# A change to a kernel

A Trainium2 kernel in raw Bass. Each change is traced through the code before it is run; then its result is given, and at the end why.

## The inputs

From the reference program:

~~~python
kernel_name = 'mk_conv_attn_hybrid_d4_conv_nchw128_r2_2c6f0f'
~~~

The reference program's inputs, by name, type and shape:

~~~text
x: float32 [8, 64, 32, 32]
L0_conv_w_theta: float32 [32, 64]
L0_conv_w_phi: float32 [32, 64]
L0_conv_w_g: float32 [32, 64]
L0_conv_w_last: float32 [64, 32]
L1_conv_w_d: float32 [64, 64, 9]
L1_conv_b_d: float32 [64]
L1_conv_w_u: float32 [64, 64, 9]
L1_conv_b_u: float32 [64]
L1_conv_w_r: float32 [64, 64, 9]
L1_conv_b_r: float32 [64]
L1_conv_w_l: float32 [64, 64, 9]
L1_conv_b_l: float32 [64]
L2_attn_Wq: float32 [512, 64]
L2_attn_Wk: float32 [512, 64]
L2_attn_Wv: float32 [512, 64]
L2_attn_Wu: float32 [64, 512]
L2_attn_bu: float32 [64]
L2_ffn_sigma: float32 [16]
L2_ffn_phi: float32 [2048, 16]
L2_ffn_M_u: float32 [4, 3, 64, 64]
L2_ffn_M_phi_plus: float32 [4, 16, 64, 64]
L2_ffn_M_phi_minus: float32 [4, 16, 64, 64]
L2_ffn_log_weights: float32 [4]
L2_ffn_gumbel: float32 [4]
L3_attn_Wq: float32 [64, 64]
L3_attn_bq: float32 [64]
L3_attn_Wk: float32 [64, 64]
L3_attn_bk: float32 [64]
L3_attn_Wv: float32 [64, 64]
L3_attn_bv: float32 [64]
L3_attn_Wo: float32 [64, 64]
L3_attn_bo: float32 [64]
L3_ffn_gate_w: float32 [32, 64]
L3_ffn_gate_b: float32 [32]
L3_ffn_weight1: float32 [32, 65, 256]
L3_ffn_weight2: float32 [32, 257, 64]
~~~

## The kernel

This version passes the check below. Parts that the changes do not touch are left out, as marked.

~~~python
import numpy as np
from contextlib import ExitStack
import concourse.bass as bass
from concourse import mybir
from concourse.alu_op_type import AluOpType as ALU
F32 = mybir.dt.float32
BF16 = mybir.dt.bfloat16
F16 = mybir.dt.float16
ACT = mybir.ActivationFunctionType
AX = mybir.AxisListType
ds = bass.ds
B, C, H, W = 8, 64, 32, 32
T = H * W
P = 2 * C
G = B // 2
HALF = (slice(0, C), slice(C, P))
BANK = 512
# ... lines 18 to 25 left out
    def sb(name, shape, dt=F32):
        return ctx.enter_context(nc.sbuf_tensor(name, shape, dt))
    def pb(name, shape, dt=F32):
        return ctx.enter_context(nc.psum_tensor(name, shape, dt))
    def sem(name):
        return nc.alloc_semaphore(name=name)
    return sb, pb, sem
def setup_stage(nc, m, ins):
    WARM = 24
    with ExitStack() as ctx:
        sb, pb, sem = open_pools(nc, ctx)
        w_in, ident_ok, zeroed, const_ok, warm = sem("w_in"), sem("ident_ok"), sem("pads_zeroed"), sem("const_ok"), sem("warmed")
        warm_ps = pb("warm_ps", [P, P])
        with nc.Block() as block:
            def load_x(eng, p):
                for q in range(2):
                    eng.dma_start(m.x[HALF[p], 2 * q:2 * q + 2, :], ins["x"][4 * q + p:4 * q + 4:2].rearrange("g c h w -> c g (h w)")).then_inc(m.x_in[q], 16)
            @block.sync
            def _(sp):
                sp.dma_start(m.w_proj[2 * CB:3 * CB, :], ins["L0_conv_w_g"]).then_inc(w_in, 16)
                sp.dma_start(m.w_last[:, :], ins["L0_conv_w_last"]).then_inc(w_in, 16)
                load_x(sp, 0)
            @block.scalar
            def _(act):
                act.dma_start(m.w_proj[0:CB, :], ins["L0_conv_w_theta"]).then_inc(w_in, 16)
                act.dma_start(m.w_proj[CB:2 * CB, :], ins["L0_conv_w_phi"]).then_inc(w_in, 16)
# ... lines 52 to 54 left out
            def _(pe):
                pe.wait_ge(ident_ok, 1)
                for n in range(WARM):
                    mm = nc.tensor.matmul(warm_ps[:, :], m.ident[:, :], m.ident[:, :], start=True, stop=True)
                mm.then_inc(warm, 1)
            @block.gpsimd
            def _(pool):
                nc.gpsimd.memset(m.ident[:, :], 0.0).then_inc(zeroed, 1)
                nc.gpsimd.memset(m.average[:, :], 0.0).then_inc(zeroed, 1)
                pool.wait_ge(zeroed, 2)
                nc.gpsimd.affine_select(out=m.ident[:, :], in_=m.ident[:, :], compare_op=ALU.not_equal, fill=1.0,
                                        base=0, pattern=[[-1, P]], channel_multiplier=1).then_inc(ident_ok, 1)
                pool.wait_ge(ident_ok, 1)
                for p in range(2):
                    nc.gpsimd.memset(m.average[HALF[p], p * C:(p + 1) * C], 1.0 / C).then_inc(const_ok, 1)
            @block.vector
            def _(dve):
                nc.vector.memset(m.eps[:, :], 1e-5)
                for t in (m.lin_q[:, :], m.lin_kv[:, :, :], m.lin_o[:, :]):
                    nc.vector.memset(t, 0.0)
                dve.wait_ge(ident_ok, 1)
                dve.wait_ge(const_ok, 2)
                nc.vector.tensor_tensor(m.centre[:, :], m.ident[:, :], m.average[:, :], ALU.subtract)
                nc.vector.tensor_copy(m.ident_bf[:, :], m.ident[:, :])
CB = C // 2
QUAD = 4
NQ = B // QUAD
# ... lines 82 to 143 stand in the diff
                    pool.wait_ge(m.x_in[q], 32)
                for par in range(2):
                    for p in range(2):
                        nc.gpsimd.tensor_copy(
                            m.rows[HALF[par], :, p::2, PADP:PADP + PAIRS].rearrange("c h g q -> c g h q"),
                            m.x[HALF[p], :, :].rearrange("c g (h q a) -> c g h q a", h=H, a=2)[:, :, :, :, par]).then_inc(placed, 1)
                        pool.wait_ge(placed, 2 * par + p + 1)
# ... lines 151 to 405 stand in the diff
    FWD, BWD = LINES - 1, LINES - 2
    with ExitStack() as ctx:
        sb, pb, sem = open_pools(nc, ctx)
        conv = [pb(f"conv{tag}{k}", [P, BANK])[:, 0:B * PAIRS].rearrange("p (b q) -> p b q", q=PAIRS) for k in range(2)]
        running = [sb(f"running{tag}{k}", [P, B, ROWP]) for k in range(2)]
        added = [sb(f"added{tag}{k}", [P, B, PAIRS]) for k in range(2)]
        fetch_ok, line_ok, conv_ok, saved, padded = (sem(n + tag) for n in ("line_fetched", "line_ready", "conv_ready", "line_saved", "running_padded"))
        def inner(tile):
            return tile[:, :, PADP:PADP + PAIRS]
        def line_of(n):
            return n if n <= FWD else 2 * FWD - n
        def taps_of(n):
            return first if n <= FWD else first + 1
        with nc.Block() as block:
            @block.tensor
            def _(pe):
                if beside is not None:
                    beside.tensor_first(pe)
                for n in range(1, FWD + BWD + 1):
# ... lines 425 to 428 left out
                    nc.tensor.matmul(conv[odd][:, :, :], m.ident[:, :], added[odd][:, :, :], start=True, stop=False)
# ... lines 430 to 439 left out
            def _(dve):
# ... lines 441 to 446 left out
                for n in range(1, FWD + BWD + 1):
# ... lines 448 to 451 left out
                    nc.vector.scalar_tensor_tensor(out=inner(running[odd]), in0=conv[odd][:, :, :], scalar=m.conv_bias[:, wn:wn + 1],
                                                   in1=added[odd][:, :, :], op0=ALU.add, op1=ALU.max).then_inc(line_ok, 1)
# ... lines 454 to 456 left out
            def _(act):
                act.sem_inc(saved, 1)
                def fetch(n):
                    back, line = n > FWD, line_of(n)
                    (lines.refetch if back else lines.fetch)(nc.scalar.copy, added[n % 2][:, :, :], line // 2, line % 2).then_inc(fetch_ok, 1)
# ... lines 462 to 487 left out
class ColumnLines:
    def __init__(self, m):
        self.rows, self.cols, self.x = m.rows, m.cols, m.x
# ... lines 491 to 497 left out
    def fetch(self, copy, dst, pair, par):
        for hp in range(2):
            last = copy(dst[HALF[hp], :, :], self.column(pair, par, hp))
# ... lines 501 to 505 left out
    def store(self, copy, line, pair, par):
        for hp in range(2):
            for p in range(2):
                last = copy(self.token(pair, par, hp, p), line[HALF[hp], p::2, :])
# ... lines 510 to 529 left out
def layernorm_stage(nc, m, out_piece, tag, extra=None, by_token=None):
    N = G * T // BANK
    TP = BANK // P
    AHEAD = 3
    with ExitStack() as ctx:
        sb, pb, sem = open_pools(nc, ctx)
        square = [sb(f"square{tag}{k}", [P, 2 * TP, C]) for k in range(2)]
        var, dev, inv = (sb(f"{n}{tag}", [P, N, 2 * TP]) for n in ("var", "dev", "inv"))
# ... lines 538 to 540 left out
        cen_ok, sq_ok, var_ok, dev_ok, inv_ok, scaled_ok, back_ok, out_ok = (sem(n + tag) for n in (
# ... lines 542 to 598 left out
CHUNK = 128
SUB = 16
NW = CHUNK // SUB
KEYS = WINDOW + SUB
# ... lines 603 to 606 left out
PER_UNIT = BANK // CHUNK
EARLY = 6
def swap_copies(nc, m, pool, units, done, ready=None):
# ... lines 610 to 617 left out
    for u in units:
        if ready is not None:
            pool.wait_ge(ready, u + 1)
        some = slice(u * PER_UNIT, (u + 1) * PER_UNIT)
# ... lines 622 to 642 left out
def window_attention_stage(nc, m, phi_rows):
    NT = 2 * 2 * NW // 2
# ... lines 645 to 648 left out
    with ExitStack() as ctx:
        sb, pb, sem = open_pools(nc, ctx)
        queries = sb("queries", [P, 2, NW, HP, SUB])
        xt = [sb(f"win_xt{k}", [P, 4, P]) for k in range(RING)]
        before = sb("win_before", [WINDOW, P])
        shifted = sb("shifted", [P, NT, KEYS])
        probs = sb("win_probs", [P, NT, C])
        probs_t = sb("win_probs_t", [P, 2, 2, 2, P])
        heads_t = sb("win_heads_t", [P, 2, 2, 4, HP, SUB])
        rmax, rsum, rinv = (sb(n, [P, NT]) for n in ("win_max", "win_sum", "win_inv"))
# ... lines 659 to 662 left out
        o_ps = z_ps[:, 0, 0, 0:2, :, :].rearrange("p j h n -> p (j h n)")
# ... lines 664 to 676 left out
        with nc.Block() as block:
# ... lines 678 to 704 left out
            def _(pe):
# ... lines 706 to 713 left out
                def scores(i):
# ... lines 715 to 744 left out
                def output(i):
                    pe.wait_ge(zt_c, i + 1)
                    for n in range(HP):
                        for p in range(2):
                            mm = nc.tensor.matmul(o_ps[HALF[p], :], m.win_vo[:, n, :], heads_t[:, :, p, :, n, :],
                                                  start=(n == 0), stop=(n == HP - 1), skip_group_check=True)
                    mm.then_inc(o_ok, 1)
                def attend(i):
                    pe.wait_ge(pt_act, i + 1)
                    pe.wait_ge(pt_dve, i + 1)
                    pe.wait_ge(xt_in[i % RING], 16 * MOVES * (i // RING + 1))
                    if i:
                        pe.wait_ge(o_c, i)
                    for p in range(2):
                        for t in range(4):
                            for high in range(2):
                                rows = slice(high * C, high * C + KEYS)
                                for r in range(2):
                                    mm = nc.tensor.matmul(z_ps[HALF[r], high, p, t, :, :].rearrange("p h n -> p (h n)"), xt[i % RING][rows, t, p * C:(p + 1) * C],
                                                          probs_t[rows, r, p, t // 2, (t % 2) * C:(t % 2 + 1) * C], start=True, stop=True)
                    mm.then_inc(z_ok, 1)
# ... lines 766 to 781 left out
            def _(act):
# ... lines 783 to 795 left out
                def take_heads(i):
                    act.wait_ge(z_ok, i + 1)
                    if i:
                        act.wait_ge(o_ok, i)
                    flat = "p a i t h n -> p (a i t h n)"
                    nc.scalar.activation(heads_t[:, :, :, :, :, :].rearrange(flat), z_ps[:, :, :, :, :, :].rearrange(flat), ACT.Copy).then_inc(zt_c, 1)
# ... lines 802 to 814 left out
            def _(dve):
# ... lines 816 to 823 left out
                def shift(i):
# ... lines 825 to 827 left out
                    for r in range(2):
                        some = slice(r * NT // 2, (r + 1) * NT // 2)
# ... lines 830 to 840 left out
                def add(i):
                    dve.wait_ge(o_ok, i + 1)
                    x = m.x_flat[:, i * CHUNK:(i + 1) * CHUNK]
                    nc.vector.scalar_tensor_tensor(out=x, in0=o_ps, scalar=m.win_bias[:, 0:1], in1=x, op0=ALU.add, op1=ALU.add).then_inc(o_c, 1)
# ... lines 845 to 867 left out
SPAN = 2 * P
SPANS = T // SPAN
TILES = T // P
PIECES16 = 2
NEAR = 3 * SPAN
PHI_ROW = SPAN + 2 * NEAR
# ... lines 874 to 884 left out
def spectral_stage(nc, m):
    KP = FILTERS // 2
    SETS = SPANS + 1
    PARTS = ((0, 1), (2, 3), (4,))
    TURN_AT = (2, 4, 6)
    UNITS = G * KP * 2
    with ExitStack() as ctx:
        sb, pb, sem = open_pools(nc, ctx)
# ... lines 893 to 899 left out
        y_ps = [pb(f"sp_y{r}", [P, 2, SPAN]) for r in range(SPANS)]
        p_ps = pb("sp_p", [P, 2, SPAN])
        t_ps = pb("sp_t", [P, BANK])
        o_ps = pb("sp_o", [P, 2, 2, T // 4])
        (u_ok, apart_ok, ar_set, zero, ut_ok, ut_hi, ut_c, p_ok, p_c, ar_ok, mix_ok, o_c, first_ok) = (sem("st_" + n) for n in (
            "u", "apart", "taps_stacked", "zeroed", "ut", "ut_high", "ut_taken", "shared", "shared_taken", "ar_done", "mixed", "added", "first"))
        late_in = [sem(f"st_late_in{k}") for k in range(2)]
        y_ok = [sem(f"st_range{r}") for r in range(SPANS)]
        y_c = [sem(f"st_range_taken{r}") for r in range(SPANS)]
# ... lines 909 to 1115 left out
HEAD_DIM = C // HEADS
# ... lines 1117 to 1121 left out
    NH = P // HEAD_DIM
    UNITS = 2 * G
# ... lines 1124 to 1126 left out
        sb, pb, sem = open_pools(nc, ctx)
# ... lines 1128 to 1131 left out
        inv = sb("lin_inv", [P, TILES, NH])
        heads = sb("lin_heads", [P, TILES, P])
# ... lines 1134 to 1137 left out
        (kv_ok, kv_c, ke_ok, mn_ok, phi_ok, s_ok, s_c, ksum, q_ok, qe_ok, pq_ok, v_ok, d_ok, h_ok, t_ok, t_c, o_ok, o_c, ones_ok) = (
            sem("l_" + n) for n in ("kv", "kv_taken", "key_exp", "key_min", "phi_k", "sums", "sums_masked", "key_sums", "q", "q_exp", "phi_q", "heads",
                                    "den", "normed", "turned", "turned_taken", "out", "added", "ones"))
# ... lines 1141 to 1282 left out
EXPERTS = 32
# ... lines 1284 to 1289 left out
QUADS = B // 4
def expert_stage(nc, m, ins, out):
    with ExitStack() as ctx:
        sb, pb, sem = open_pools(nc, ctx)
# ... lines 1294 to 1296 left out
        probs = [sb(f"ex_probs{q}", [P, T]) for q in range(QUADS)]
# ... lines 1298 to 1304 left out
        made = sb("ex_made", [C, B, EXPERTS])
# ... lines 1306 to 1316 left out
        o_ok = [sem(f"e_out{h}") for h in range(2)]
        s_ca = sem("e_spread_act")
        (g_t, g_c, zeroed, l_ok, x_t, x_c, lg_ok, mx_ok, e_ok, step, keep_ok, k_t, k_c, p_ok, p_c, h_ok, h_c, ht_ok, ht_c, m_ok, m_c, s_t, s_c, o_c, done, b_c) = (
            sem("e_" + n) for n in ("gate_turned", "gate_taken", "zeroed", "logits", "x_turned", "x_taken", "lg", "max", "exp", "step", "kept", "kept_turned",
                                    "kept_taken", "pooled", "pooled_taken", "hidden", "gelu", "hidden_turned", "hidden_taken", "made", "made_taken", "spread_turned", "spread", "added", "stored", "b2"))
# ... lines 1322 to 1490 left out
    sb, pb, sem = open_pools(nc, ctx)
# ... lines 1492 to 1495 left out
    raw.phi = sb("phi_in", [P, T // P, FILTERS])
# ... lines 1497 to 1511 left out
    for dst, n in ((raw.wq, "Wq"), (raw.wk, "Wk"), (raw.wv, "Wv")):
# ... lines 1513 to 1534 left out
        for dst, n in ((m.plus, "M_phi_plus"), (m.minus, "M_phi_minus")):
# ... lines 1536 to 1538 left out
        sb, pb, sem = open_pools(nc, ctx)
# ... lines 1540 to 1545 left out
        self.both = sb("phi_both", [FILTERS, NEAR])
        self.size = sb("phi_size", [FILTERS, 4])
        self.ones, self.diag = sb("phi_ones", [FILTERS, P]), sb("phi_diag", [FILTERS, FILTERS])
        self.col = sb("pick_col", [P, 4])
        self.turned = pb("conv_turned", [P, SHIFTS, 2, C])
# ... lines 1551 to 1734 left out
        nc, both, phi_t, far = self.nc, self.both, self.phi_t, slice(SPAN + NEAR, PHI_ROW)
# ... lines 1736 to 1797 left out
        sb, pb, sem = open_pools(nc, whole)
# ... lines 1799 to 1801 left out
        m.ident, m.ident_bf = sb("ident", [P, P]), sb("ident_bf", [P, P], BF16)
# ... lines 1803 to 1811 left out
        m.x_in = [sem(f"x_in{q}") for q in range(2)]
# ... lines 1813 to 1816 left out
            m.rows, m.cols = sb("rows", [P, H, B, ROWP]), sb("cols", [P, W, B, ROWP])
            m.toeplitz, m.conv_bias = sb("toeplitz", [P, 4, SHIFTS, P]), sb("conv_bias", [P, 4])
            m.w_proj = sb("w_proj", [3 * CB, C])
            m.w_last = sb("w_last", [C, C // 2])
# ... lines 1821 to 1841 left out
                    m.pieces, m.swapped = sb("pieces", [P, CHUNKS, PIECE]), sb("pieces_swapped", [P, CHUNKS, PIECE])
# ... lines 1843 to 1872 left out
~~~

## The check

Each version is built for the chip and then run in the instruction-level simulator with its race detector on. The run must end, and the outputs must be finite and agree with the reference within bounds. A version can fail by a data race, a semaphore race, a deadlock, NaN or inf, wrong values, a read of memory that it has not written, or a refusal by the build. The simulator fills memory that was never written with NaN and refuses most reads of bytes that still belong to an earlier tile. The race detector takes semaphore waits and drains, with what follows from them, as order. Queue order serves between TensorE's matmuls and transposes, except in the row-tile case below; on another engine it does not order a compute instruction's write after an earlier compute instruction's read, whatever the distance. It also counts as data races, when nothing orders them, two engines on one PSUM bank and 32-partition quadrant, reads included; two matmuls from different row tiles of one tiling mode into one bank and quadrant; and two Pool instructions in which different Q7 cores both read or both write the same 16 partitions, the cores being counted from each operand's start partition. A wait on an engine's compute instruction covers its earlier compute instructions. Most reads of SBUF or PSUM bytes last written under another tensor's name are refused, padding included.

## Change 1, to the kernel above

~~~diff
--- before.py
+++ after.py
@@ -82,62 +82,88 @@
 def nonlocal_stage(nc, m, extra):
     NB = T // P
     NH = T // BANK
-    ROWS = NQ * NB * QUAD
-    PAIRED = ROWS // 2
-    UNITS = NQ * NH * NB
-    GROUPS_Y = NQ * NH
+    NW = NQ * NH
+    PER = NB // NH
+    UNITS = NW * NB
+    WIDE = 3 * CB
+    CUTS = 3
+    TINY_BOUND = 1e-15
+    ONE = 2.0 ** 15
+    def rows_pairs(w, h):
+        return [("rows", h, w, kk) for kk in range(PER)]
+    def made_pairs(h):
+        return [("theta", h, 0, 0), ("phi", h, 0, 0)]
+    lane = (made_pairs(0) + rows_pairs(0, 0) + made_pairs(1) + rows_pairs(0, 1)
+            + rows_pairs(1, 0) + made_pairs(2) + rows_pairs(1, 1) + made_pairs(3)
+            + rows_pairs(2, 2) + rows_pairs(2, 3) + rows_pairs(3, 2) + rows_pairs(3, 3))
+    last_of = [max(n for n, e in enumerate(lane) if e[0] == "rows" and e[2] == w) for w in range(NW)]
+    rows_before = [2 * sum(e[0] == "rows" for e in lane[:n]) for n in range(len(lane) + 1)]
+    made_before = [2 * n - rows_before[n] for n in range(len(lane) + 1)]
+    AHEAD = last_of[0] + 2
+    lane_end = [AHEAD]
+    for u in range(UNITS):
+        lane_end.append(min(len(lane), lane_end[-1] + (2 if u < NB and u % 2 == 0 else 1)))
+    ring_order = []
+    for u in range(UNITS):
+        w = u // NB
+        if u % NB == 0:
+            ring_order.append(("shift", w, 0))
+        ring_order += [("probs", u, 0), ("probs", u, 1)]
+        if u % NB == 1 and w:
+            ring_order += [("out", w - 1, 0), ("out", w - 1, 1)]
+        ring_order += [("probs", u, 2), ("probs", u, 3)]
+    ring_order += [("out", NW - 1, 0), ("out", NW - 1, 1)]
+    ring_at = {use: n for n, use in enumerate(ring_order)}
     with ExitStack() as ctx:
         sb, pb, sem = open_pools(nc, ctx)
         scratch = m.mix[:, :, :, :, :].rearrange("p k s a e -> p (k s a e)")
-        theta = [scratch[:, q * T:(q + 1) * T] for q in range(NQ)]
-        phi = [scratch[:, (NQ + q) * T:(NQ + q + 1) * T] for q in range(NQ)]
-        vt = scratch[:, 2 * NQ * T:2 * NQ * T + NB * B * CB].rearrange("p (k b c) -> p k b c", k=NB, b=B)
-        theta_b = sb("nl_theta_b", [P, NQ, T])
-        phi_b = sb("nl_phi_b", [P, NQ, BANK])
-        wide = theta_b[:, :, :].rearrange("p q (k i c) -> p q k i c", k=NB, i=QUAD)
-        proj = sb("nl_proj", [P, 3, 2, CB])
-        last = sb("nl_last", [P, QUAD, C])
+        vt = scratch[:, 0:NB * B * CB].rearrange("p (k b c) -> p k b c", k=NB, b=B)
+        theta, phi = (sb("nl_" + n, [P, B, T], F16) for n in ("theta", "phi"))
         spare = m.cols[:, :, :, :].rearrange("p w b r -> p (w b r)")
         probs_t = [spare[:, k * QUAD * BANK:(k + 1) * QUAD * BANK].rearrange("p (i n) -> p i n", i=QUAD) for k in range(2)]
         heads = [spare[:, (2 * QUAD + k) * BANK:(2 * QUAD + k + 1) * BANK] for k in range(2)]
-        spent = [sb(f"nl_spent{k}", [P, T], BF16) for k in range(2)]
-        nmax, rsum, rest = (sb("nl_" + n, [P, NQ, NB, QUAD]) for n in ("max", "sum", "rest"))
-        pieces = sb("nl_pieces", [P, NQ, NB, QUAD, CB], BF16)
-        shift_t = [sb(f"nl_shift_t{q}", [P, T], BF16) for q in range(NQ)]
-        ones = sb("nl_ones", [P, P], BF16)
-        scale_t = [sb(f"nl_scale_t{k}", [P, BANK]) for k in range(2)]
-        ps = [pb(f"nl_ps{k}", [P, T]) for k in range(4)]
-        ring = [ps[2], ps[0], ps[1]]
-        y_ps, o_ps = ps[3][:, 0:BANK], ps[3][:, BANK:T]
-        wt_ok, wt_c, lt_ok, lt_c, cleared, zeroed, placed = (sem("nl_" + n) for n in (
-            "proj_turned", "proj_taken", "last_turned", "last_taken", "cleared", "rows_zeroed", "x_placed"))
-        q_ok, q_act, q_dve, q_pool, v_ok, v_c = (sem("nl_" + n) for n in (
-            "projected", "taken_act", "taken_dve", "swapped_pool", "values", "values_taken"))
-        s_ok, mx_ok, ex_ok, cut_step, cut_ok, turn_ok, turn_c, wide_ok = (sem("nl_" + n) for n in (
-            "scores", "max", "exp", "cut_step", "shift_cut", "shift_turned", "shift_taken", "scale_wide"))
-        t_ok, p_ok, a_ok, y_c, o_ok, o_c = (sem("nl_" + n) for n in (
-            "scores_t", "probs_t", "attended", "heads_taken", "out", "out_taken"))
+        turned = sb("nl_turned", [P, 2 * CB])
+        proj = sb("nl_proj", [P, 2, WIDE])
+        proj_g = sb("nl_proj_g", [P, 2, CB])
+        last = sb("nl_last", [P, QUAD, C])
+        nmax, rest = (sb("nl_" + n, [P, NW, PER, QUAD]) for n in ("max", "rest"))
+        pieces = sb("nl_pieces", [P, NW, PER, QUAD, CB], F16)
+        ident16 = sb("nl_ident16", [P, P], F16)
+        ones = sb("nl_ones", [P, P])
+        diag_w, diag_x = sb("nl_diag_w", [P, WIDE]), sb("nl_diag_x", [P, P])
+        size_w, size_x, most, fac = sb("nl_size_w", [P, 1]), sb("nl_size_x", [P, 3]), sb("nl_most", [P, 4]), sb("nl_fac", [P, 5])
+        inv = sb("nl_inv", [P, BANK])
+        slot = [pb(f"nl_slot{k}", [P, T]) for k in range(2)]
+        ring_ps = pb("nl_ring", [P, T])
+        both_ps = pb("nl_heads", [P, T])
+        y_ps, sum_ps = both_ps[:, 0:BANK], both_ps[:, BANK:T]
+        wt_ok, wt_c, lt_ok, lt_c, cleared, const_ok, zeroed, placed, g_ok = (sem("nl_" + n) for n in (
+            "proj_turned", "proj_taken", "last_turned", "last_taken", "cleared", "ones_set", "rows_zeroed", "x_placed", "proj_g"))
+        size_step, diag_w_ok, diag_x_ok, big_w, big_x, scaled_ok, fac_ok = (sem("nl_" + n) for n in (
+            "size_step", "w_diag", "x_diag", "w_sizes", "x_sizes", "proj_scaled", "exp_scale"))
+        v_ok, v_c, q_ok, hi_ok, s_ok, slot_done = (sem("nl_" + n) for n in (
+            "values", "values_taken", "projected", "high_piece", "scores", "slot_done"))
+        cut_step, cut_ok, turn_ok, turn_c = (sem("nl_" + n) for n in ("cut_step", "shift_cut", "shift_turned", "shift_taken"))
+        t_ok, p_ok, a_ok, inv_ok, y_c, o_ok, o_c = (sem("nl_" + n) for n in (
+            "scores_t", "probs_t", "attended", "sums_inverted", "heads_taken", "out", "out_taken"))
         def rows_of(im):
             return slice(im * CB, (im + 1) * CB)
-        def slots(s):
-            n = s + 1 if s else 0
-            return ps[2 * (n % 2)], ps[2 * (n % 2) + 1]
-        TURN_AT = {2: 0, 6: 1}
-        SCALE_AT = 4
+        def ring(use):
+            k = ring_at[use] % 2
+            return ring_ps[:, k * BANK:(k + 1) * BANK]
+        def images(n):
+            return 2 * lane[n][1], 2 * lane[n][1] + 1
         with nc.Block() as block:
             @block.gpsimd
             def _(pool):
-                nc.gpsimd.memset(proj[:, :, :, :], 0.0).then_inc(cleared, 1)
+                nc.gpsimd.memset(proj_g[:, :, :], 0.0).then_inc(cleared, 1)
                 nc.gpsimd.memset(last[:, :, :], 0.0).then_inc(cleared, 1)
-                nc.gpsimd.memset(ones[:, :], 1.0).then_inc(cleared, 1)
-                nc.gpsimd.memset(pieces[:, :, :, :, :], 0.0).then_inc(cleared, 1)
-                pool.wait_ge(q_act, 3)
-                pool.wait_ge(q_dve, 5)
-                for g in range(2):
-                    nc.gpsimd.tensor_copy(theta_b[HALF[1 - g], 1, :], theta[1][HALF[g], :]).then_inc(q_pool, 1)
-                    pool.wait_ge(q_pool, 2 * g + 1)
-                    nc.gpsimd.tensor_copy(phi_b[HALF[1 - g], 1, :], phi[1][HALF[g], BANK:T]).then_inc(q_pool, 1)
-                    pool.wait_ge(q_pool, 2 * g + 2)
+                nc.gpsimd.memset(ones[:, :], 1.0).then_inc(const_ok, 1)
+                pool.wait_ge(const_ok, 1)
+                nc.gpsimd.memset(pieces[:, :, :, :, :], 0.0).then_inc(const_ok, 1)
+                pool.wait_ge(const_ok, 2)
+                nc.gpsimd.memset(phi[WIDE:WIDE + CUTS, :, :], ONE).then_inc(const_ok, 1)
+                pool.wait_ge(const_ok, 3)
                 nc.gpsimd.memset(m.rows[:, :, :, :], 0.0).then_inc(zeroed, 1)
                 pool.wait_ge(zeroed, 1)
                 for q in range(NQ):
@@ -151,255 +177,234 @@
             @block.tensor
             def _(pe):
                 for p in range(2):
-                    mm = nc.tensor.matmul(ps[2][HALF[p], 0:3 * CB], m.w_proj[:, :], m.ident[0:3 * CB, 0:3 * CB], start=True, stop=True)
+                    mm = nc.tensor.matmul(slot[1][HALF[p], 0:WIDE], m.w_proj[:, :], m.ident[0:WIDE, 0:WIDE], start=True, stop=True)
                 mm.then_inc(wt_ok, 1)
                 for im in range(QUAD):
-                    mm = nc.tensor.matmul(ps[3][rows_of(im), 0:C], m.w_last[:, :], m.ident[0:C, 0:C], start=True, stop=True)
+                    mm = nc.tensor.matmul(both_ps[rows_of(im), 0:C], m.w_last[:, :], m.ident[0:C, 0:C], start=True, stop=True)
                 mm.then_inc(lt_ok, 1)
-                pe.wait_ge(wt_c, 2)
-                def project(q):
-                    pe.wait_ge(m.x_in[q], 32)
-                    if q:
-                        pe.wait_ge(lt_c, QUAD)
-                    for kind in range(2):
+                def values(half):
+                    pe.wait_ge(m.x_in[half], 32)
+                    out = (ring_ps, both_ps)[half]
+                    for g in (2 * half, 2 * half + 1):
+                        for k in range(NB):
+                            mm = nc.tensor.matmul(out[:, (g % 2) * BANK + k * C:(g % 2) * BANK + (k + 1) * C], m.x[:, g, k * P:(k + 1) * P],
+                                                  proj_g[:, :, :].rearrange("p a k -> p (a k)"), start=True, stop=True)
+                    mm.then_inc(v_ok, 1)
+                def lane_pair(n):
+                    kind, h, w, kk = lane[n]
+                    if kind == "rows":
+                        k = (w % NH) * PER + kk
+                        for p, im in enumerate(images(n)):
+                            pe.wait_ge(slot_done, 2 * n + p - 1)
+                            for c in range(NH):
+                                mm = nc.tensor.matmul(slot[p][:, c * BANK:(c + 1) * BANK], theta[0:WIDE, im, k * P:(k + 1) * P],
+                                                      phi[0:WIDE, im, c * BANK:(c + 1) * BANK], start=True, stop=True)
+                            mm.then_inc(s_ok, 1)
+                    else:
+                        if n:
+                            pe.wait_ge(slot_done, 2 * n)
                         for c in range(NH):
-                            for g in range(2):
-                                mm = nc.tensor.matmul(ps[2 * q + kind][HALF[g], c * BANK:(c + 1) * BANK], proj[:, kind, :, :].rearrange("p a k -> p (a k)"),
-                                                      m.x[:, 2 * q + g, c * BANK:(c + 1) * BANK], start=True, stop=True)
-                        mm.then_inc(q_ok, 1)
-                def values():
-                    pe.wait_ge(q_act, 3)
-                    pe.wait_ge(q_dve, 5)
-                    for half in range(2):
-                        for g in (2 * half, 2 * half + 1):
-                            for k in range(NB):
-                                mm = nc.tensor.matmul(ps[2 + half][:, (g % 2) * BANK + k * C:(g % 2) * BANK + (k + 1) * C], m.x[:, g, k * P:(k + 1) * P],
-                                                      proj[:, 2, :, :].rearrange("p a k -> p (a k)"), start=True, stop=True)
-                        mm.then_inc(v_ok, 1)
-                def score(s):
-                    q, k, pair = s // (2 * NB), s // 2 % NB, s % 2
-                    if s == 0:
-                        pe.wait_ge(q_act, 2)
-                        pe.wait_ge(q_dve, 4)
-                    elif s == 1:
-                        pe.wait_ge(ex_ok, 2)
-                    elif s == 2:
-                        pe.wait_ge(v_c, 2)
-                    if s == PAIRED // 2:
-                        pe.wait_ge(q_pool, 4)
-                    for j, im in enumerate((2 * pair, 2 * pair + 1)):
-                        if s >= 3:
-                            pe.wait_ge(ex_ok, 2 * s - 3 + j)
-                        nc.tensor.matmul(slots(s)[j][:, 0:BANK], theta[q][rows_of(im), k * P:(k + 1) * P], phi[q][rows_of(im), 0:BANK], start=True, stop=True)
-                        far = rows_of((im + 2) % QUAD)
-                        nc.tensor.matmul(slots(s)[j][:, BANK:T], theta_b[far, q, k * P:(k + 1) * P], phi_b[far, q, :], start=True, stop=True).then_inc(s_ok, 1)
-                def turn_shift(q, c, out):
-                    for k in range(c * NB // NH, (c + 1) * NB // NH):
-                        mm = nc.tensor.matmul(out[:, k * P - c * BANK:(k + 1) * P - c * BANK], pieces[:, q, k, :, :].rearrange("p a c -> p (a c)"), m.ident_bf[:, :],
-                                              start=True, stop=True)
-                    return mm
-                def score_t(u):
-                    q, c, k = u // (NH * NB), u // NB % NH, u % NB
-                    out = [ring[(2 * u + im // 2) % 3][:, (im % 2) * BANK:(im % 2 + 1) * BANK] for im in range(QUAD)]
-                    def shifted(pair, start):
-                        for im in (2 * pair, 2 * pair + 1):
-                            some = slice(im * CB, im * CB + 3)
-                            mm = nc.tensor.matmul(out[im], ones[some, :], shift_t[q][some, c * BANK:(c + 1) * BANK], start=start, stop=not start)
-                        return mm
-                    if u == 0:
-                        pe.wait_ge(turn_c, 1)
-                        pe.wait_ge(ex_ok, ROWS - 3)
-                    elif u == 1:
-                        pe.wait_ge(ex_ok, ROWS)
-                    else:
-                        pe.wait_ge(p_ok, 2 * u - 2)
-                    if u == NH * NB:
-                        pe.wait_ge(turn_c, 3)
-                    shifted(0, True)
-                    if u == 0:
-                        pe.wait_ge(ex_ok, ROWS - 1)
-                    else:
-                        pe.wait_ge(p_ok, 2 * u - 1)
-                    for im in range(QUAD):
-                        mm = nc.tensor.matmul(out[im], phi[q][rows_of(im), k * P:(k + 1) * P], theta[q][rows_of(im), c * BANK:(c + 1) * BANK],
-                                              start=(im >= 2), stop=(im < 2))
-                        if im == 1:
-                            mm.then_inc(t_ok, 1)
-                    shifted(1, False).then_inc(t_ok, 1)
+                            for p in range(2):
+                                mm = nc.tensor.matmul(slot[p][0:WIDE, c * BANK:(c + 1) * BANK], proj[HALF[p], int(kind == "phi"), :],
+                                                      m.x[HALF[p], h, c * BANK:(c + 1) * BANK], start=True, stop=True)
+                                if c == NH - 1:
+                                    mm.then_inc(q_ok, 1)
+                def take_ring(use):
+                    n = ring_at[use]
+                    if n >= 2:
+                        kind, a, b = ring_order[n - 2]
+                        if kind == "probs":
+                            pe.wait_ge(p_ok, QUAD * a + b + 1)
+                        elif kind == "shift":
+                            pe.wait_ge(turn_c, QUAD * (a + 1))
+                        else:
+                            pe.wait_ge(o_c, 2 * a + b + 1)
+                    return ring(use)
+                def turn_shift(w):
+                    pe.wait_ge(cut_ok, w + 1)
+                    out = take_ring(("shift", w, 0))
+                    for kk in range(PER):
+                        mm = nc.tensor.matmul(out[:, kk * P:(kk + 1) * P], pieces[:, w, kk, :, :].rearrange("p i c -> p (i c)"), ident16[:, :], start=True, stop=True)
+                    mm.then_inc(turn_ok, 1)
+                def score_t(u, i):
+                    w, k = u // NB, u % NB
+                    im, c = (w // NH) * QUAD + i, w % NH
+                    out = take_ring(("probs", u, i))
+                    if k == 0:
+                        pe.wait_ge(turn_c, QUAD * w + i + 1)
+                    nc.tensor.matmul(out, phi[0:WIDE + CUTS, im, k * P:(k + 1) * P], theta[0:WIDE + CUTS, im, c * BANK:(c + 1) * BANK],
+                                     start=True, stop=True).then_inc(t_ok, 1)
                 def attend(u):
-                    q, k = u // (NH * NB), u % NB
-                    pe.wait_ge(p_ok, 2 * u + 2)
-                    if k == 0 and u:
-                        pe.wait_ge(y_c, u // NB)
-                    for im in range(QUAD):
-                        mm = nc.tensor.matmul(y_ps[rows_of(im), :], vt[:, k, q * QUAD + im, :], probs_t[u % 2][:, im, :], start=(k == 0), stop=(k == NB - 1))
+                    w, k = u // NB, u % NB
+                    q = w // NH
+                    pe.wait_ge(p_ok, QUAD * (u + 1))
+                    if k == 0 and w:
+                        pe.wait_ge(y_c, w)
+                    for i in range(QUAD):
+                        nc.tensor.matmul(y_ps[rows_of(i), :], vt[:, k, q * QUAD + i, :], probs_t[u % 2][:, i, :], start=(k == 0), stop=(k == NB - 1))
+                    for i in range(QUAD):
+                        mm = nc.tensor.matmul(sum_ps[rows_of(i), :], ones[:, 0:CB], probs_t[u % 2][:, i, :], start=(k == 0), stop=(k == NB - 1))
                     mm.then_inc(a_ok, 1)
-                uses = 0
-                def use_out():
-                    nonlocal uses
-                    if uses:
-                        pe.wait_ge(o_c, uses)
-                    uses += 1
                 def output(w, pair):
                     pe.wait_ge(y_c, w + 1)
-                    use_out()
+                    out = take_ring(("out", w, pair))
                     for im in (2 * pair, 2 * pair + 1):
                         for par in range(2):
-                            mm = nc.tensor.matmul(o_ps[HALF[par], (im % 2) * BANK // 2:(im % 2 + 1) * BANK // 2], last[:, im, :], heads[w % 2][:, par::2],
+                            mm = nc.tensor.matmul(out[HALF[par], (im % 2) * BANK // 2:(im % 2 + 1) * BANK // 2], last[:, im, :], heads[w % 2][:, par::2],
                                                   start=True, stop=True)
                     mm.then_inc(o_ok, 1)
-                def turn_scale(w):
-                    q, c = w // NH, w % NH
-                    pe.wait_ge(wide_ok, q + 1)
-                    use_out()
-                    for k in range(NB // NH):
-                        mm = nc.tensor.matmul(o_ps[:, k * P:(k + 1) * P], wide[:, q, c * NB // NH + k, :, :].rearrange("p i c -> p (i c)"), m.ident[:, :],
-                                              start=True, stop=True)
-                    mm.then_inc(o_ok, 1)
-                project(0)
-                project(1)
-                score(0)
-                values()
-                for s in range(1, PAIRED):
-                    score(s)
-                pe.wait_ge(cut_ok, 1)
-                pe.wait_ge(ex_ok, ROWS - 2)
-                turn_shift(0, 0, ps[3][:, 0:BANK])
-                turn_shift(0, 1, ps[3][:, BANK:T]).then_inc(turn_ok, 1)
-                score_t(0)
-                score_t(1)
+                pe.wait_ge(const_ok, 1)
+                pe.wait_ge(diag_w_ok, 1)
+                nc.tensor.matmul(slot[0][:, 0:WIDE], ones[0:WIDE, :], diag_w[0:WIDE, :], start=True, stop=True).then_inc(big_w, 1)
+                pe.wait_ge(g_ok, 2)
+                values(0)
+                pe.wait_ge(diag_x_ok, 1)
+                nc.tensor.matmul(slot[0][:, BANK:BANK + P], ones[:, :], diag_x[:, :], start=True, stop=True).then_inc(big_x, 1)
+                pe.wait_ge(lt_c, QUAD)
+                values(1)
+                pe.wait_ge(scaled_ok, 6)
+                for n in range(AHEAD):
+                    lane_pair(n)
+                pe.wait_ge(v_c, 2)
                 for u in range(UNITS):
-                    attend(u)
-                    if u + 2 < UNITS:
-                        score_t(u + 2)
-                    if u >= NB and u % NB < 2:
-                        output(u // NB - 1, u % NB)
-                    if u in TURN_AT:
-                        pe.wait_ge(cut_ok, 2)
-                        use_out()
-                        turn_shift(1, TURN_AT[u], o_ps).then_inc(o_ok, 1)
-                    if u % NB == SCALE_AT:
-                        turn_scale(u // NB)
-                output(GROUPS_Y - 1, 0)
-                output(GROUPS_Y - 1, 1)
+                    w = u // NB
+                    if u % NB == 0:
+                        turn_shift(w)
+                    score_t(u, 0)
+                    score_t(u, 1)
+                    if u:
+                        attend(u - 1)
+                    if u % NB == 1 and w:
+                        output(w - 1, 0)
+                        output(w - 1, 1)
+                    score_t(u, 2)
+                    score_t(u, 3)
+                    for n in range(lane_end[u], lane_end[u + 1]):
+                        lane_pair(n)
+                attend(UNITS - 1)
+                output(NW - 1, 0)
+                output(NW - 1, 1)
             @block.scalar
             def _(act):
                 act.wait_ge(lt_ok, 1)
-                act.wait_ge(cleared, 4)
+                act.wait_ge(cleared, 2)
                 for im in range(QUAD):
-                    nc.scalar.copy(last[rows_of(im), im, :], ps[3][rows_of(im), 0:C]).then_inc(lt_c, 1)
-                act.wait_ge(q_ok, 1)
-                nc.scalar.copy(theta[0], ps[0][:, :]).then_inc(q_act, 1)
-                act.wait_ge(q_act, 1)
-                nc.scalar.copy(theta_b[HALF[1], 0, :], theta[0][HALF[0], :]).then_inc(q_act, 1)
-                act.wait_ge(q_ok, 3)
-                nc.scalar.copy(theta[1], ps[2][:, :]).then_inc(q_act, 1)
-                for n in range(ROWS):
-                    s, j = n // 2, n % 2
-                    q, k, im = n // (NB * QUAD), n // QUAD % NB, n % QUAD
-                    if n == 2:
-                        act.wait_ge(v_ok, 1)
-                        nc.scalar.copy(vt[:, :, 0:QUAD, :].rearrange("p k (g a) c -> p k g (a c)", g=2), ps[2][:, :].rearrange("p (g k c) -> p k g c", g=2, k=NB)).then_inc(v_c, 1)
-                    act.wait_ge(mx_ok, n + 1)
-                    if n >= 2:
-                        act.wait_ge(ex_ok, n - 1)
-                    nc.scalar.activation(spent[j][:, :], slots(s)[j][:, :], ACT.Exp, bias=nmax[:, q, k, im:im + 1],
-                                         accum_out=rsum[:, q, k, im:im + 1]).then_inc(ex_ok, 1)
-                for j in range(2 * UNITS):
-                    u, pair = j // 2, j % 2
-                    act.wait_ge(t_ok, j + 1)
-                    if u >= 2 and pair == 0:
-                        act.wait_ge(a_ok, u - 1)
-                    nc.scalar.activation(probs_t[u % 2][:, 2 * pair:2 * pair + 2, :].rearrange("p a n -> p (a n)"), ring[j % 3][:, :], ACT.Exp).then_inc(p_ok, 1)
+                    nc.scalar.copy(last[rows_of(im), im, :], both_ps[rows_of(im), 0:C]).then_inc(lt_c, 1)
+                for half in range(2):
+                    act.wait_ge(v_ok, half + 1)
+                    nc.scalar.copy(vt[:, :, QUAD * half:QUAD * (half + 1), :].rearrange("p k (g a) c -> p k g (a c)", g=2),
+                                   (ring_ps, both_ps)[half][:, :].rearrange("p (g k c) -> p k g c", g=2, k=NB)).then_inc(v_c, 1)
+                def high_pieces(n):
+                    if lane[n][0] != "rows":
+                        into = theta if lane[n][0] == "theta" else phi
+                        for p, im in enumerate(images(n)):
+                            act.wait_ge(q_ok, made_before[n] + p + 1)
+                            nc.scalar.copy(into[0:WIDE, im, :], slot[p][0:WIDE, :]).then_inc(hi_ok, 1)
+                for n in range(AHEAD):
+                    high_pieces(n)
+                act.wait_ge(fac_ok, 1)
+                for u in range(UNITS):
+                    w = u // NB
+                    if u % NB == 0:
+                        act.wait_ge(turn_ok, w + 1)
+                        out = ring(("shift", w, 0))
+                        c = w % NH
+                        for i in range(QUAD):
+                            nc.scalar.copy(theta[WIDE:WIDE + CUTS, (w // NH) * QUAD + i, c * BANK:(c + 1) * BANK], out[i * CB:i * CB + CUTS, :]).then_inc(turn_c, 1)
+                    for i in range(QUAD):
+                        act.wait_ge(t_ok, QUAD * u + i + 1)
+                        if u >= 2 and i == 0:
+                            act.wait_ge(a_ok, u - 1)
+                        nc.scalar.activation(probs_t[u % 2][:, i, :], ring(("probs", u, i)), ACT.Exp, scale=fac[:, 4:5]).then_inc(p_ok, 1)
+                    for n in range(lane_end[u], lane_end[u + 1]):
+                        high_pieces(n)
             @block.vector
             def _(dve):
+                steps = 0
+                def step(made):
+                    nonlocal steps
+                    made.then_inc(size_step, 1)
+                    steps += 1
+                    dve.wait_ge(size_step, steps)
+                step(nc.vector.tensor_reduce(size_w[0:WIDE, :], m.w_proj[:, :], axis=AX.X, op=ALU.max, apply_absolute_value=True))
+                nc.vector.tensor_scalar(diag_w[0:WIDE, :], m.ident[0:WIDE, 0:WIDE], size_w[0:WIDE, 0:1], None, ALU.mult).then_inc(diag_w_ok, 1)
                 dve.wait_ge(wt_ok, 1)
-                dve.wait_ge(cleared, 4)
+                dve.wait_ge(cleared, 1)
                 for p in range(2):
-                    nc.vector.tensor_copy(proj[HALF[p], :, p, :], ps[2][HALF[p], 0:3 * CB].rearrange("p (n k) -> p n k", n=3)).then_inc(wt_c, 1)
-                dve.wait_ge(q_ok, 2)
-                nc.vector.tensor_copy(phi[0], ps[1][:, :]).then_inc(q_dve, 1)
-                dve.wait_ge(q_act, 1)
-                nc.vector.tensor_copy(theta_b[HALF[0], 0, :], theta[0][HALF[1], :]).then_inc(q_dve, 1)
-                dve.wait_ge(q_dve, 1)
-                for g in range(2):
-                    nc.vector.tensor_copy(phi_b[HALF[1 - g], 0, :], phi[0][HALF[g], BANK:T]).then_inc(q_dve, 1)
-                dve.wait_ge(q_ok, 4)
-                nc.vector.tensor_copy(phi[1], ps[3][:, :]).then_inc(q_dve, 1)
-                def cut(q):
-                    steps = 3 * q
-                    nc.vector.tensor_copy(pieces[:, q, :, :, 0], nmax[:, q, :, :]).then_inc(cut_step, 1)
-                    dve.wait_ge(cut_step, steps + 1)
-                    nc.vector.tensor_tensor(rest[:, q, :, :], nmax[:, q, :, :], pieces[:, q, :, :, 0], ALU.subtract).then_inc(cut_step, 1)
-                    dve.wait_ge(cut_step, steps + 2)
-                    nc.vector.tensor_copy(pieces[:, q, :, :, 1], rest[:, q, :, :]).then_inc(cut_step, 1)
-                    dve.wait_ge(cut_step, steps + 3)
-                    nc.vector.tensor_tensor(pieces[:, q, :, :, 2], rest[:, q, :, :], pieces[:, q, :, :, 1], ALU.subtract).then_inc(cut_ok, 1)
-                def scale(q):
-                    inv = rest[:, q, :, :]
-                    nc.vector.reciprocal(inv, rsum[:, q, :, :]).then_inc(cut_step, 1)
-                    dve.wait_ge(cut_step, 3 * NQ + q + 1)
-                    nc.vector.tensor_copy(wide[:, q, :, :, :].rearrange("p k i c -> p (k i) c"),
-                                          inv.rearrange("p k i -> p (k i)").to_broadcast([P, NB * QUAD, CB])).then_inc(wide_ok, 1)
-                for n in range(ROWS):
-                    s, j = n // 2, n % 2
-                    q, k, im = n // (NB * QUAD), n // QUAD % NB, n % QUAD
-                    if n == 2:
-                        dve.wait_ge(v_ok, 2)
-                        nc.vector.tensor_copy(vt[:, :, QUAD:B, :].rearrange("p k (g a) c -> p k g (a c)", g=2), ps[3][:, :].rearrange("p (g k c) -> p k g c", g=2, k=NB)).then_inc(v_c, 1)
-                    dve.wait_ge(s_ok, n + 1)
-                    nc.vector.tensor_reduce(nmax[:, q, k, im:im + 1], slots(s)[j][:, :], axis=AX.X, op=ALU.max, negate=True).then_inc(mx_ok, 1)
-                    if n == ROWS // NQ + 1:
-                        dve.wait_ge(mx_ok, ROWS // NQ)
-                        cut(0)
-                dve.wait_ge(turn_ok, 1)
-                nc.vector.tensor_copy(shift_t[0][:, :], ps[3][:, :]).then_inc(turn_c, 1)
-                dve.wait_ge(mx_ok, ROWS)
-                cut(1)
-                dve.wait_ge(cut_ok, 2)
-                dve.wait_ge(ex_ok, ROWS)
-                scale(0)
-                scale(1)
-                uses = 0
-                def use_out():
-                    nonlocal uses
-                    uses += 1
-                    dve.wait_ge(o_ok, uses)
-                def take_shift(c):
-                    use_out()
-                    nc.vector.tensor_copy(shift_t[1][:, c * BANK:(c + 1) * BANK], o_ps).then_inc(turn_c, 1)
-                    dve.wait_ge(turn_c, c + 2)
-                    dve.sem_inc(o_c, 1)
-                def take_scale(w):
-                    use_out()
-                    nc.vector.tensor_copy(scale_t[w % 2][:, :], o_ps).then_inc(o_c, 1)
+                    nc.vector.tensor_copy(proj_g[HALF[p], p, :], slot[1][HALF[p], 2 * CB:3 * CB]).then_inc(g_ok, 1)
+                nc.vector.tensor_copy(turned[:, :], slot[1][:, 0:2 * CB]).then_inc(wt_c, 1)
+                nc.vector.tensor_copy(ident16[:, :], m.ident[:, :]).then_inc(wt_c, 1)
+                for q in range(NQ):
+                    dve.wait_ge(m.x_in[q], 32)
+                    step(nc.vector.tensor_reduce(size_x[:, q:q + 1], m.x[:, 2 * q:2 * q + 2, :].rearrange("p g n -> p (g n)"), axis=AX.X, op=ALU.max, apply_absolute_value=True))
+                step(nc.vector.tensor_tensor(size_x[:, 2:3], size_x[:, 0:1], size_x[:, 1:2], ALU.max))
+                nc.vector.tensor_scalar(diag_x[:, :], m.ident[:, :], size_x[:, 2:3], None, ALU.mult).then_inc(diag_x_ok, 1)
+                dve.wait_ge(big_w, 1)
+                step(nc.vector.tensor_reduce(most[:, 0:3], slot[0][:, 0:WIDE].rearrange("p (n k) -> p n k", n=3), axis=AX.X, op=ALU.max))
+                dve.wait_ge(big_x, 1)
+                step(nc.vector.tensor_reduce(most[:, 3:4], slot[0][:, BANK:BANK + P], axis=AX.X, op=ALU.max))
+                step(nc.vector.tensor_scalar(fac[:, 0:2], most[:, 0:2], most[:, 3:4], TINY_BOUND, ALU.mult, ALU.max))
+                step(nc.vector.reciprocal(fac[:, 2:4], fac[:, 0:2]))
+                dve.wait_ge(wt_c, 1)
+                for kind in range(2):
+                    for copy in range(3):
+                        nc.vector.tensor_scalar(proj[:, kind, copy * CB:(copy + 1) * CB], turned[:, kind * CB:(kind + 1) * CB], fac[:, 2 + kind:3 + kind], 64.0,
+                                                ALU.mult, ALU.mult).then_inc(scaled_ok, 1)
+                nc.vector.tensor_scalar(fac[:, 4:5], fac[:, 0:1], fac[:, 1:2], 2.0 ** -12, ALU.mult, ALU.mult).then_inc(fac_ok, 1)
+                def cut(w):
+                    own = 4 * w
+                    dve.wait_ge(slot_done, 2 * (last_of[w] + 1))
+                    nc.vector.tensor_scalar(rest[:, w, :, :], nmax[:, w, :, :], 1.0 / ONE, None, ALU.mult).then_inc(cut_step, 1)
+                    dve.wait_ge(cut_step, own + 1)
+                    nc.vector.tensor_copy(pieces[:, w, :, :, 0], rest[:, w, :, :]).then_inc(cut_step, 1)
+                    dve.wait_ge(cut_step, own + 2)
+                    nc.vector.tensor_tensor(rest[:, w, :, :], rest[:, w, :, :], pieces[:, w, :, :, 0], ALU.subtract).then_inc(cut_step, 1)
+                    dve.wait_ge(cut_step, own + 3)
+                    nc.vector.tensor_copy(pieces[:, w, :, :, 1], rest[:, w, :, :]).then_inc(cut_step, 1)
+                    dve.wait_ge(cut_step, own + 4)
+                    nc.vector.tensor_tensor(pieces[:, w, :, :, 2], rest[:, w, :, :], pieces[:, w, :, :, 1], ALU.subtract).then_inc(cut_ok, 1)
+                def lane_pair(n):
+                    kind, h, w, kk = lane[n]
+                    for p, im in enumerate(images(n)):
+                        if kind == "rows":
+                            dve.wait_ge(s_ok, rows_before[n] + p + 1)
+                            i = im % QUAD
+                            nc.vector.tensor_reduce(nmax[:, w, kk, i:i + 1], slot[p][:, :], axis=AX.X, op=ALU.max, negate=True).then_inc(slot_done, 1)
+                        else:
+                            dve.wait_ge(hi_ok, made_before[n] + p + 1)
+                            into, low = (theta, slice(CB, 2 * CB)) if kind == "theta" else (phi, slice(2 * CB, 3 * CB))
+                            nc.vector.tensor_tensor(into[low, im, :], slot[p][low, :], into[low, im, :], ALU.subtract).then_inc(slot_done, 1)
+                    if n in last_of:
+                        if n == last_of[0]:
+                            dve.wait_ge(const_ok, 3)
+                        cut(last_of.index(n))
                 def take_heads(w):
                     dve.wait_ge(a_ok, NB * (w + 1))
+                    nc.vector.reciprocal(inv[:, :], sum_ps).then_inc(inv_ok, 1)
+                    dve.wait_ge(inv_ok, w + 1)
                     if w >= 2:
-                        dve.wait_ge(o_ok, first_out[w - 2] + 1)
-                    dve.wait_ge(o_c, scale_use[w])
-                    nc.vector.tensor_tensor(heads[w % 2][:, :], y_ps, scale_t[w % 2][:, :], ALU.mult).then_inc(y_c, 1)
+                        dve.wait_ge(o_ok, 2 * (w - 1))
+                    nc.vector.tensor_tensor(heads[w % 2][:, :], y_ps, inv[:, :], ALU.mult).then_inc(y_c, 1)
                 def add(w, pair):
                     q, c = w // NH, w % NH
-                    use_out()
+                    dve.wait_ge(o_ok, 2 * w + pair + 1)
                     dst = m.rows[:, c * H // NH:(c + 1) * H // NH, QUAD * q + 2 * pair:QUAD * q + 2 * pair + 2, PADP:PADP + PAIRS]
-                    nc.vector.tensor_tensor(dst, o_ps.rearrange("p (b h q) -> p h b q", b=2, h=H // NH), dst, ALU.add).then_inc(o_c, 1)
-                dve.wait_ge(placed, 4)
-                scale_use, first_out = [], []
-                for w in range(GROUPS_Y):
-                    if w:
-                        first_out.append(uses + 1)
+                    nc.vector.tensor_tensor(dst, ring(("out", w, pair)).rearrange("p (b h q) -> p h b q", b=2, h=H // NH), dst, ALU.add).then_inc(o_c, 1)
+                for n in range(AHEAD):
+                    lane_pair(n)
+                for u in range(UNITS):
+                    w = u // NB
+                    if u % NB == 0 and w:
+                        take_heads(w - 1)
+                    if u % NB == 1 and w:
+                        dve.wait_ge(placed, 4)
                         add(w - 1, 0)
                         add(w - 1, 1)
-                    if w == 0:
-                        take_shift(0)
-                    take_scale(w)
-                    scale_use.append(uses)
-                    if w == 0:
-                        take_shift(1)
-                    take_heads(w)
-                add(GROUPS_Y - 1, 0)
-                add(GROUPS_Y - 1, 1)
+                    for n in range(lane_end[u], lane_end[u + 1]):
+                        lane_pair(n)
+                take_heads(NW - 1)
+                add(NW - 1, 0)
+                add(NW - 1, 1)
             extra(block)
 def conv_passes(nc, m, lines, first, tag, extra, beside=None):
     LINES = H
~~~

### Trace

1. Hunks.
- The first replaces `nonlocal_stage`'s constants with `lane`, `lane_end` and `ring_order`. It adds fp16 `theta`/`phi` [P, 8, 1024], the sizing buffers and `inv`. PSUM becomes `slot[0..1]`, `ring_ps` and `both_ps`, and some of the semaphores are new. The Pool memsets change.
- The second rewrites the PE, ACT and DVE streams: values, lane pairs, shift turning, transposed scores, attention with sums, and output.

2. Numbers: NB=8, NH=2, NW=4, PER=4, UNITS=32, WIDE=96. The lane is:
- 0 theta0, 1 phi0, 2-5 rows(w0,h0), 6-7 made 1
- 8-11 rows(w0,h1), 12-15 rows(w1,h0), 16-17 made 2
- 18-21 rows(w1,h1), 22-23 made 3
- 24-31 rows w2, 32-39 rows w3

`last_of`=[11,21,31,39] and AHEAD=13. `lane_end` reaches 25 at u=8, 33 at u=16 and 40 after u=22. Each window's last rows pair is therefore issued before its `turn_shift`.

3. Space. PSUM is four tensors of 4 KiB, exactly 16 KiB as before. In SBUF about 42.5 KiB replaces about 31 KiB. The whole total cannot be formed from the printed lines, so growth of about 11.5 KiB remains a small risk. Semaphores go from 27 to 33 here; the kernel's total is not printed either.

4. Pool. `memset(phi[96:99])` starts at partition 96, so its first core touches partitions that core 6 wrote in earlier memsets. `pool.wait_ge(const_ok, 2)` precedes it and `wait_ge(const_ok, 3)` follows it, which closes the cross-core case. DVE waits `const_ok` 3 before the first `cut`, so `pieces` is zeroed first. PE reads `phi[96:99]` only after `turn_c`, which follows `turn_ok`, `cut_ok` and DVE's wait on 3.

5. Sizing.
- `ones[0:96].T @ diag_w` puts row k's absolute maximum in column k on all partitions. The reduction by n=3 gives the theta, phi and g maxima. `diag_x` works the same way.
- Every dependent DVE step waits `size_step`, and `turned` is covered by `wt_c` 1. PE waits `scaled_ok` 6 before the lane, which also orders the reads of slot[0] and slot[1] and the write of `ident16`.
- Bank check: big_x writes bank 1 of slot[0] while DVE may read bank 0, so there is no collision.
- The `w_in` wait is in left-out lines of the earlier stage.

6. Arithmetic. `proj` carries 64/(wmax·xmax), so |theta'| is at most 64·64=4096, which fits fp16. Rows 0:32 are hi·hi, rows 32:64 are theta low × phi hi, and rows 64:96 are theta hi × phi low. The product descales by fac0·fac1/4096, which is `fac[:,4]`. The shift is `nmax`/32768, at most 32·4096²/32768=16384, also fitting fp16. Three pieces times ONE restore it, and subnormal loss is at most about 2^-9 in raw units before a tiny scale. The sum over keys comes from `ones[:, 0:CB]` with the same probabilities, so normalisation agrees.

7. Layout. `load_x` puts image 2g+p at half p, group g; `images(n)` gives 2h and 2h+1, read through `m.x[HALF[p], h]`. Rows use k=(w%2)·4+kk, `turn_shift` writes columns kk·128+p, and ACT copies them to block c=w%NH of theta rows 96:99. `score_t` reads that block. These agree.

8. Slot reuse.
- A rows pair waits `slot_done` 2n+p-1. At n=2, p=0 that is 3: theta of images 0 and 1, and phi of image 0. At p=1 it is 4. The previous use of slot p is count 2(n-1)+p+1, the same number.
- A made pair waits 2n, covering both slots. DVE's low-piece write waits `hi_ok`, so ACT's read and write are behind it.
- Do the two K=64 row tiles of a made pair meet in a bank? They write slot[0] and slot[1], which are disjoint. `q_ok` is incremented in issue order, and the Trainium skill's TensorE page states that matmuls complete in program order.

9. Ring.
- The order is shift0, probs(0,0..3), and so on. At u=9 it is probs(9,0),(9,1), out(0,0),(0,1), probs(9,2),(9,3). The PE code issues `score_t` 0 and 1, attend, output, then `score_t` 2 and 3: the same order.
- Two uses back, probs(9,2) waits `o_c` 1 and probs(9,3) waits `o_c` 2. The shift at u=8 waits `p_ok` 31, for probs(7,2). The first uses follow `v_c` 2. ACT and DVE therefore never share a bank with a PE write.

10. Could the streams deadlock?
- At u=8 PE needs `cut_ok` 2, and DVE handled pair 21 in its u=5 batch. DVE's `take_heads(0)` needs `a_ok` 8; attend(7) is issued at u=8 before lane pair 25, so pair 25 can wait for DVE.
- At u=9 attend(8) needs `p_ok` 36 and `y_c` 1, both reachable. `add(0,0)` needs `o_ok` 1 and `placed` 4, and `placed` depends only on `x_in`.
- At u=2 made pair 17 needs DVE's pair 16, which needs ACT's `high_pieces(16)` after probs(2,3), already issued.
- At u=24 `cut_ok` 4 came from pair 39 at u=22. The tail attends 31, then outputs after `y_c` 4. No cycle appears.

11. Same-engine write after read on DVE. `reciprocal(inv)` for w=1 rewrites what the tensor_tensor of w=0 read. It follows `a_ok` 16, whose group's attend(8) waited `y_c` 1, the increment of that reader, so it is ordered. `heads[w%2]` waits `o_ok` 2(w-1), which is 2 at w=2. In `cut`, `own=4*w` matches four `cut_step` increments, and each rewrite of `rest` waits for its reader. `probs_t` waits `a_ok` u-1, so attend(u-2) has finished.

12. Operand legality. fp16 pairs with fp16 and fp32 with fp32 in every matmul. K is 99, 96, 128 or 64 at starts 0 and 64. ACT moves three partitions from starts 0/32/64/96 to 96. DVE instructions have at most one PSUM tensor input. SBUF inputs share a start quadrant. `apply_absolute_value=True` on the reduction is a builder argument that the printed lines cannot confirm.

13. Weighing. No ordering, count or value fault was found. The riskiest new access is `score_t` reading theta/phi rows 96:99, closed by `pe.wait_ge(turn_c, QUAD * w + i + 1)` and DVE's `const_ok` 3. The remaining doubt is SBUF space and builder arguments. The forecast is a pass.

Verdict before the run: it passes the check (chance of passing: 82 in 100).

### Result

The version passed the check. It also gave the right result on a Trainium2 chip.

## Why change 1 passed

A near version failed with a data race:

~~~text
RaceCondition: Serialization hazard (Pool instruction with Q7 core 6 writing SBUF partitions 96-111 then Pool instruction with Q7 core 0 writing SBUF partitions 96-111): the earlier instruction is Pool instruction #14 and engine Pool is only synchronized with Pool instructions through #10 when the current instruction issues; two Q7 cores both reading, or both writing, the same 16 SBUF partitions at the same time can corrupt data and hang the Pool engine (seen on trn2 hardware). Make the Pool engine wait for the earlier instruction's completion before it issues the current one.
Earlier instruction:
[cut]
~~~

From that version to this one:

~~~diff
--- before.py
+++ after.py
@@ -160,6 +160,9 @@
                 nc.gpsimd.memset(last[:, :, :], 0.0).then_inc(cleared, 1)
                 nc.gpsimd.memset(ones[:, :], 1.0).then_inc(const_ok, 1)
+                pool.wait_ge(const_ok, 1)
                 nc.gpsimd.memset(pieces[:, :, :, :, :], 0.0).then_inc(const_ok, 1)
+                pool.wait_ge(const_ok, 2)
                 nc.gpsimd.memset(phi[WIDE:WIDE + CUTS, :, :], ONE).then_inc(const_ok, 1)
+                pool.wait_ge(const_ok, 3)
                 nc.gpsimd.memset(m.rows[:, :, :, :], 0.0).then_inc(zeroed, 1)
                 pool.wait_ge(zeroed, 1)
@@ -251,4 +254,5 @@
                                                   start=True, stop=True)
                     mm.then_inc(o_ok, 1)
+                pe.wait_ge(const_ok, 1)
                 pe.wait_ge(diag_w_ok, 1)
                 nc.tensor.matmul(slot[0][:, 0:WIDE], ones[0:WIDE, :], diag_w[0:WIDE, :], start=True, stop=True).then_inc(big_w, 1)
~~~

The easiest place to break it is Pool's run of memsets. `pieces` starts at partition 0, so its core 6 writes partitions 96-111. `nc.gpsimd.memset(phi[WIDE:WIDE + CUTS, :, :], ONE)` starts at partition 96, so core 0 writes there. The rule comes from the check and the message: cores are counted from the operand's start, and two Q7 cores writing the same 16 partitions need a completion wait between them. The GPSIMD skill page adds that consecutive Pool instructions are no barrier between cores.

Here `pool.wait_ge(const_ok, 2)` stands before the `phi` memset, and `pool.wait_ge(const_ok, 3)` stands before the start-0 memset of `m.rows`. The near version lacked these waits. Its message names core 6 writing 96-111 and then core 0 writing 96-111, with Pool synchronized only through #10 while the earlier instruction is #14. That fits a start-0 memset (likely `pieces`) followed by the `phi` memset. The reverse overlap, `phi` then `m.rows`, is what the wait on 3 covers; that alone is not run.

The later readers of those rows are held by DVE's `dve.wait_ge(const_ok, 3)` before the first `cut`, and then by the `cut_ok`, `turn_ok`, `turn_c` chain.

The trace in hindsight. The forecast was right. Step 4 decided it: it found the start-96 memset and both waits around it. Step 10 is false where it says "`placed` depends only on `x_in`": Pool first passes `const_ok` 3 and `zeroed` 1, and each copy is followed by a wait on `placed`. These are Pool's own increments, so no cycle results. Step 5 used `ones` in the sizing matmul without naming `pe.wait_ge(const_ok, 1)`, the line that orders it after Pool's memset. The pass settles the doubts over SBUF space, the semaphore total and `apply_absolute_value=True`. Step 3 (the totals) and the `w_in` remark in step 5 rested on left-out lines.

To carry over. When a change adds a Pool memset whose operand starts at a partition other than 0, map its Q7 cores from that start and look for a completion wait both before it and before the next Pool instruction on the same partitions.
